# A change to a kernel

A Trainium2 kernel in raw Bass. Each change is traced through the code before it is run; then its result is given, and at the end why.

## The inputs

From the reference program:

~~~python
kernel_name = 'mk_prb_d1_jaxref_r8_654f49'
~~~

The reference program's inputs, by name, type and shape:

~~~text
L0_attn_x: float32 [2, 1024, 128]
L0_attn_Wq: float32 [128, 128]
L0_attn_Wk: float32 [128, 128]
L0_attn_Wv: float32 [128, 128]
L0_attn_Wo: float32 [128, 128]
L0_attn_lambda_q1: float32 [8]
L0_attn_lambda_k1: float32 [8]
L0_attn_lambda_q2: float32 [8]
L0_attn_lambda_k2: float32 [8]
L0_ffn_W1: float32 [128, 32]
L0_ffn_b1: float32 [32]
L0_ffn_W2: float32 [32, 8]
L0_ffn_b2: float32 [8]
L0_ffn_Wa: float32 [8, 128, 512]
L0_ffn_Wb: float32 [8, 512, 128]
~~~

## The kernel

This version passes the check below. Parts that the changes do not touch are left out, as marked.

~~~python
from contextlib import ExitStack
import math
import numpy as np
import concourse.bass as bass
from concourse import mybir
ALU = mybir.AluOpType
ACT = mybir.ActivationFunctionType
F32 = mybir.dt.float32
F32R = mybir.dt.float32r
I32 = mybir.dt.int32
AX = mybir.AxisListType
P = 128
BATCH, SEQ = 2, 1024
TOKENS = BATCH * SEQ
TILES = TOKENS // P
TB = SEQ // P
BANK = 512
CHUNKS = TOKENS // BANK
CB = SEQ // BANK
HEADS, SUBHEADS, DQ, DV = 8, 16, 8, 16
# ... lines 21 to 25 left out
QUAD = 32
GJ = P // QUAD
GB = SUBHEADS // GJ
GROUPS = BATCH * GB
PROD_ROWS = 3 * DQ
MAX_ROW = PROD_ROWS
ZONES, TOP_K, FF, ROUTER = 8, 3, 512, 32
FC = FF // P
PICKS = TOP_K * BATCH
UZ = CB * FC
UNITS = PICKS * UZ
H_LEAD = 3
H_BUFS = 4
# ... lines 39 to 46 left out
KQ_OWN, KQ_BUFS = 3, 5
LEAD_BANKS = 3
LEAD = UNITS * LEAD_BANKS // GJ
SLOTS = 2 * ALL_UNITS + 2 * GROUPS
MAX_STEPS = 116
# ... lines 52 to 58 stand in the diff
def half_slot(hx):
    return min(33 * hx + 44, SLOTS - 1)
def lead_slots(n):
    return [divmod(x, GJ) for x in range(n * LEAD_BANKS, (n + 1) * LEAD_BANKS)]
def lead_ring(t, k):
# ... lines 64 to 70 stand in the diff
        extra = (t % 8 == 2 and t > 2) + (t == QUADS - 1)
        for k in range(GJ + extra):
# ... lines 73 to 79 left out
def last_lead_slot(banks, steps=UNITS):
    t, k = lead_slots(steps - 1)[-1]
    return max(x for x in range(quad_slot(t) + k + 1) if SLOT_BANK[x] in banks)
# ... lines 83 to 86 left out
HEADS_AT = (MAX_STEPS + 4, MAX_STEPS + 5, ALL_STEPS - 3)
PLACE = (0, 2, 1, 3)
# ... lines 89 to 101 stand in the diff
        ps = ctx.enter_context(nc.psum_tensor("ps", [P, 8, BANK], F32))
        base = (nc.sbuf_base + 31) // 32 * 32
        ctx.enter_context(nc.sbuf_tensor("arena", [P, ARENA // 4], F32))
        def region(start, *parts):
            at, made = start, []
            for name, shape, dt in parts:
                made.append(nc.alloc_sbuf_tensor_at(name, shape, dt, offset=base + at))
# ... lines 109 to 115 stand in the diff
            ("V", [P, GROUPS * TB * 2 * QUAD], F32),
            ("xnH", [P, TOKENS], F32R), ("xnL", [P, TOKENS], F32R),
            ("Q", [P, KQ_OWN, SEQ], F32R), ("K", [P, KQ_OWN, SEQ], F32R),
            ("lam_in", [DQ, 4], F32), ("w1_in", [P, ROUTER], F32), ("b1_in", [ROUTER, 1], F32),
            ("w2_in", [ROUTER, ZONES], F32), ("b2_in", [1, ZONES], F32), ("eps", [P, 1], F32),
            ("stats", [P, TILES, 6], F32), ("mv", [P, TILES, 2], F32), ("rstd", [P, TILES], F32), ("shift", [P, TILES], F32),
# ... lines 122 to 128 stand in the diff
            ("tab", [P, 4, SEQ], F32),
            ("rope", [P, 2, BANK], F32))
# ... lines 131 to 138 stand in the diff
            ("wb_f", [P, 2, FF], F32), ("wbH", [P, 2, FF], F32R), ("wbL", [P, 2, FF], F32R),
            ("h", [P, HF_BUFS, BANK], F32), ("hH", [P, H_BUFS, BANK], F32R), ("hL", [P, H_BUFS, BANK], F32R),
# ... lines 141 to 145 left out
        assert r3b <= r3 and max(r4, r4b) <= ARENA, (ARENA, r1, r2, r3, r4, r4b)
        V = V1[:].rearrange("p (g t h d) -> p g t h d", g=GROUPS, t=TB, h=2)
# ... lines 148 to 153 stand in the diff
        k_scr = nc.dram_tensor("k_scr", (GROUPS, P, SEQ), F32, kind="Internal").ap()
        q_scr = nc.dram_tensor("q_scr", (GROUPS, P, SEQ), F32, kind="Internal").ap()
# ... lines 156 to 162 stand in the diff
            sem("scr_out"), sem("fill_out"), sem("qmax_in"), sem("out_done"))
        kq_in = [sem(f"kq_in{i}") for i in range(KQ_BUFS)]
        sp_waited, pool_waited = sem("sp_waited"), sem("pool_waited")
        fills, fills2 = sem("fills"), sem("fills2")
        zeros_done, warm, mv_done, sd_done, shift_done, xn_done, xa_done = sem("zeros_done"), sem("warm"), sem("mv_done"), sem("sd_done"), sem("shift_done"), sem("xn_done"), sem("xa_done")
        xt_done, xh_done, xl_done, id_done = sem("xt_done"), sem("xh_done"), sem("xl_done"), sem("id_done")
        wh_done, w_split = sem("wh_done"), sem("w_split")
        proj_done, rot_done, rope_done, ropeh_done, ropel_done = (
            sem("proj_done"), sem("rot_done"), sem("rope_done"), sem("ropeh_done"), sem("ropel_done"))
        v_done, v_out = sem("v_done"), sem("v_out")
        vt_ps, vt_done = sem("vt_ps"), sem("vt_done")
        pool_ps, pool_done, hid_ps, hid_sb, logit_ps, negl, expl, wsel, wb_ps, wbc_done = (
# ... lines 175 to 180 stand in the diff
        wbh_done, wb_split, h_done, hl_done = sem("wbh_done"), sem("wb_split"), sem("h_done"), sem("hl_done")
        g1_done, gelu_done, hs_free, z_out = sem("g1_done"), sem("gelu_done"), sem("hs_free"), sem("z_out")
        slot_made = [sem(f"made{j}") for j in range(GJ)]
        half_made, slot_read, neg_f_done, neg_high, neg_done = (
            sem("half_made"), sem("slot_read"), sem("neg_f_done"), sem("neg_high"), sem("neg_done"))
# ... lines 186 to 189 left out
        heads_ps, sq_done, ss_done, std_done, rcp_done, rms_done, an_done, ant_done, o_ps, o_done = (
            sem("heads_ps"), sem("sq_done"), sem("ss_done"), sem("std_done"), sem("rcp_done"), sem("rms_done"),
            sem("an_done"), sem("ant_done"), sem("o_ps"), sem("o_done"))
        block = ctx.enter_context(nc.Block())
        @block.sync
        def _(sp):
# ... lines 196 to 202 stand in the diff
                for half in range(2):
                    sp.dma_start(scr[half * GB:(half + 1) * GB].rearrange("g (j s r) t -> (g j) s r t", j=GJ, r=DQ)[:, 3],
                                 source).then_inc(fill_out, 16)
            sp.wait_ge(fills2, 1)
            fill_rows(k_scr, V1[:, 0:SEQ])
            sp.wait_ge(zeros_done, 1)
# ... lines 209 to 220 stand in the diff
            def raw_load(e, zone):
                sp.sem_inc(sp_waited, 1)
                sp.dma_start(wa_raw[:, e % 2, :], wa[zone]).then_inc(raw_in[e % 2], 16)
                sp.dma_start(wb_raw[:, e % 2, :], wb[zone]).then_inc(raw_in[e % 2], 16)
            def raw_next(e):
                sp.wait_ge(wa_split, e + 1)
                sp.sem_inc(sp_waited, 1)
                sp.wait_ge(wb_done, e + 1)
                raw_load(e + 2, zones[e + 2])
            def kq_load(i):
                sp.sem_inc(sp_waited, 1)
                sp.dma_start(Ks[i % KQ_BUFS].bitcast(F32), k_scr[i]).then_inc(kq_in[i % KQ_BUFS], 16)
                sp.dma_start(Qs[i % KQ_BUFS].bitcast(F32), q_scr[i]).then_inc(kq_in[i % KQ_BUFS], 16)
            def max_rows(hx):
                i, half = hx // 2, hx % 2
                sp.wait_ge(slot_read, half_slot(hx) + 1)
                for part, row in ((max_hl[0:16], MAX_ROW), (max_hl[16:32], MAX_ROW + 1)):
                    dst = Qs[i % KQ_BUFS][row:P:QUAD, half * BANK:(half + 1) * BANK].bitcast(F32)
# ... lines 239 to 266 stand in the diff
            sp.wait_ge(g1_done, UNITS)
            sp.sem_inc(sp_waited, 1)
            for i in range(KQ_OWN, KQ_BUFS):
# ... lines 270 to 285 left out
        def _(pool):
            nc.gpsimd.memset(eps[:], EPS).then_inc(fills, 1)
            nc.gpsimd.memset(V1[:], 1.0).then_inc(fills2, 1)
            pool.wait_ge(wh_done, 1)
# ... lines 290 to 300 stand in the diff
            def rope_add(m):
                pool.wait_ge(rot_done, 2 * (m + 1))
                if m >= 2:
# ... lines 304 to 323 stand in the diff
            def wb_zone_low(e):
                par = e % 2
                pool.wait_ge(wbh_done, e + 1)
                nc.gpsimd.tensor_tensor(wbL[:, par, :], wb_f[:, par, :], wbH[:, par, :], ALU.subtract).then_inc(wb_split, 1)
# ... lines 328 to 336 left out
            def h_low(n):
                pool.wait_ge(gelu_done, n + 1)
                pool.sem_inc(pool_waited, 1)
                pool.wait_ge(hs_free, n + 1)
# ... lines 341 to 363 stand in the diff
                if n % UZ == 5 and e < PICKS:
                    wb_zone_low(e)
# ... lines 366 to 391 left out
                    shares_of_rows(s // TB - 1)
        @block.scalar
# ... lines 394 to 399 stand in the diff
            nc.scalar.activation(lt[:, 7:8], eps[:], ACT.Sqrt).then_inc(warm, 1)
            act.wait_ge(w_arr, 16)
            nc.scalar.activation(wH[:], w_in[:], ACT.Copy).then_inc(wh_done, 1)
            def root(b):
                act.wait_ge(mv_done, TB * (b + 1))
                nc.scalar.activation(rstd[:, b * TB:(b + 1) * TB], mv[:, b * TB:(b + 1) * TB, 1], ACT.Sqrt,
                                     bias=eps[:, 0:1]).then_inc(sd_done, 1)
            def normal(b):
                act.wait_ge(shift_done, b + 1)
                for n in range(b * TB + FC, (b + 1) * TB):
                    nc.scalar.activation(XN[:, n, :], X[:, n, :], ACT.Identity, scale=rstd[:, n:n + 1],
                                         bias=shift[:, n:n + 1]).then_inc(xa_done, 1)
            def xn_high(c):
# ... lines 413 to 471 stand in the diff
                    act.wait_ge(hl_done, n + 1 - HF_BUFS)
                nc.scalar.activation(h[:, n % HF_BUFS, :], ps[:, 6 + n % 2, :], ACT.Gelu_apprx_tanh).then_inc(h_done, 1)
                act.wait_ge(hs_free, n + 1)
                nc.scalar.activation(hH[:, n % H_BUFS, :], ps[:, 6 + n % 2, :], ACT.Gelu_apprx_tanh).then_inc(gelu_done, 1)
            def wb_zone_high(e):
                act.wait_ge(wb_done, e + 1)
                nc.scalar.activation(wbH[:, e % 2, :], wb_f[:, e % 2, :], ACT.Copy).then_inc(wbh_done, 1)
            def sums_copy(c):
                act.wait_ge(hs_free, H_BUFS + sum_steps(c))
                nc.scalar.activation(zT[:, c * BANK:(c + 1) * BANK], ps[:, c, :], ACT.Copy).then_inc(z_out, 1)
# ... lines 482 to 492 stand in the diff
            def exps(n, par):
                for jj in range(2):
# ... lines 495 to 504 left out
            def roots(c, end):
                act.wait_ge(ss_done, end)
                nc.scalar.activation(sd[:, c:end, :], ss[:, c:end, :], ACT.Sqrt, scale=1.0 / DV,
                                     bias=epsc[:, 0:1]).then_inc(std_done, 1)
# ... lines 509 to 528 left out
        def _(dve):
# ... lines 530 to 535 left out
            def statistics(b):
                dve.wait_ge(x_in[b], 16)
                for n in range(b * TB, (b + 1) * TB):
                    last = nc.vector.bn_stats(stats[:, n, :], X[:, n, :])
# ... lines 540 to 543 left out
            def normal(b):
                r, v, t = rstd[:, b * TB:(b + 1) * TB], lnt[:, 0, :], lnt[:, 1, :]
                dve.wait_ge(sd_done, b + 1)
                link(nc.vector.reciprocal(r, r))
                link(nc.vector.tensor_scalar(v, mv[:, b * TB:(b + 1) * TB, 1], EPS, -0.5, ALU.add, ALU.mult))
                link(nc.vector.tensor_tensor(t, r, r, ALU.mult))
                link(nc.vector.tensor_tensor(t, t, v, ALU.mult))
                link(nc.vector.scalar_tensor_tensor(r, t, 1.5, r, ALU.add, ALU.mult))
                nc.vector.scalar_tensor_tensor(shift[:, b * TB:(b + 1) * TB], mv[:, b * TB:(b + 1) * TB, 0], -1.0, r,
                                               ALU.mult, ALU.mult).then_inc(shift_done, 1)
                for n in range(b * TB, b * TB + FC):
                    nc.vector.tensor_scalar(XN[:, n, :], X[:, n, :], mv[:, n, 0:1], rstd[:, n:n + 1],
                                            ALU.subtract, ALU.mult).then_inc(xn_done, 1)
            def xn_low(c):
# ... lines 558 to 569 stand in the diff
                    nc.vector.tensor_tensor(rot[:, m % ROT_BUFS, r, :], ps[:, proj_bank(k), :],
                                            tab[:, 2 * kind + r, c * BANK:(c + 1) * BANK],
# ... lines 572 to 590 stand in the diff
                if e >= 2:
                    dve.wait_ge(hs_free, H_BUFS + UZ * (e - 1))
                w = wbc[:, e:e + 1]
                nc.vector.tensor_scalar(wb_f[:, par, :], wb_raw[:, par, :], w, None, ALU.mult).then_inc(wb_done, 1)
# ... lines 595 to 601 stand in the diff
            eq = rt[:, 128:192].rearrange("b (e j) -> b e j", j=ZONES)
            tri = cst[0:BATCH, C_TRI:C_TRI + 64].rearrange("b (e j) -> b e j", j=ZONES)
# ... lines 604 to 613 left out
            at = rt[:, 64:64 + TOP_K * ZONES].rearrange("b (r e) -> b r e", e=ZONES)
# ... lines 615 to 622 left out
            nc.vector.tensor_scalar(pick[:], rt[:, 35:35 + TOP_K], ZONES - 1.0, None, ALU.min).then_inc(pick_done, 1)
            link(nc.vector.tensor_tensor(both[:, 0], at, rt[:, 16:24].unsqueeze(1).broadcast_to([BATCH, TOP_K, ZONES]),
                                         ALU.mult))
            link(nc.vector.tensor_reduce(rt[:, 32:32 + TOP_K], both[:, 0], AX.X, ALU.add))
            link(nc.vector.tensor_reduce(rt[:, 3:4], rt[:, 32:32 + TOP_K], AX.X, ALU.add))
# ... lines 628 to 641 stand in the diff
                nc.vector.tensor_reduce(part_max[:, tile // FC % 2, j * FC + tile % FC, sh:sh + 1],
                                        ps[:, SLOT_BANK[quad_slot(t) + k], :], AX.X, ALU.max).then_inc(slot_read, 1)
# ... lines 644 to 659 left out
            def lambdas():
# ... lines 661 to 674 left out
                nc.vector.scalar_tensor_tensor(comb[:], cst[:, C_E1:C_E1 + 2 * QUAD], nlc, comb[:],
                                               ALU.mult, ALU.add).then_inc(comb_done, 1)
# ... lines 677 to 682 stand in the diff
                if part == 0:
                    dve.wait_ge(a_out, a + 1)
# ... lines 685 to 738 left out
        def _(pe):
            mm = nc.tensor.matmul
            def keep_warm(n):
                for _ in range(n):
                    mm(ps[:, 7, :], Q[:, 1, 0:P], Q[:, 1, 0:BANK], start=True, stop=True)
# ... lines 744 to 746 left out
            def turn(c):
                pe.wait_ge(xa_done if c % CB else xn_done, FC * (c // CB + 1))
                for k in range(FC):
                    last = nc.tensor.transpose(ps[:, c, k * P:(k + 1) * P], XN[:, c * FC + k, :], ident)
                last.then_inc(xt_done, 1)
            def pool_sums(b):
                for n in range(b * TB, (b + 1) * TB):
                    last = mm(ps[:, 7, 96 + b:97 + b], XN[:, n, :], cst[:, C_ONE:C_ONE + 1], start=n == b * TB,
                              stop=n == (b + 1) * TB - 1)
                last.then_inc(pool_ps, 1)
            def three(o, lh, ll, rh, rl, start, stop):
                mm(o, lh, rh, start=start, stop=False)
                mm(o, lh, rl, start=False, stop=False)
                return mm(o, ll, rh, start=False, stop=stop)
# ... lines 761 to 832 stand in the diff
                c, f, par = chunk(n), n % FC, n // UZ % 2
                t = slice(c * BANK, (c + 1) * BANK)
# ... lines 835 to 837 left out
            def second(n):
                f = n % FC
                end = n // UZ % TOP_K == TOP_K - 1 and f == FC - 1
                par, f = n // UZ % 2, slice(f * P, (f + 1) * P)
                mm(ps[:, chunk(n), :], wbH[:, par, f], hH[:, n % H_BUFS, :], start=False, stop=False, skip_group_check=True)
# ... lines 843 to 856 stand in the diff
                if SLOT_BEFORE[x] is not None:
                    pe.wait_ge(slot_read, SLOT_BEFORE[x] + 1)
                elif SLOT_BANK[x] < CB:
                    pe.wait_ge(z_out, SLOT_BANK[x] + 1)
            def half_transpose(hx):
# ... lines 862 to 865 left out
                ring_free(x)
                nc.tensor.transpose(ps[0:32, SLOT_BANK[x], 0:P], neg_max[:, hx % 2, :].bitcast(F32), ident).then_inc(half_made, 1)
# ... lines 868 to 875 stand in the diff
                if k == GJ - 1 and t % TB == 2 and t > 2:
                    half_transpose(t // TB - 1)
            def heads_sum(c):
# ... lines 879 to 882 left out
                for g in range(GB):
# ... lines 884 to 886 left out
                    last = mm(o[:, :, g // 2, :], comb[:], U[:, a * HALF_U:(a + 1) * HALF_U], start=True, stop=True)
# ... lines 888 to 893 left out
            def probs_v(s, par):
                st = s % TB
                for k in range(GJ):
                    j = PLACE[k]
                    last = mm(ps[QUAD * j:QUAD * (j + 1), B_PV, :], Vg[:, par, st, j // 2, :], E[:, s % 2, k, :],
# ... lines 899 to 907 stand in the diff
                    if a % UZ == 0:
                        pe.wait_ge(wa_split, a // UZ + 1)
# ... lines 910 to 918 stand in the diff
                second(n)
            pe.wait_ge(qmax_in, 32)
            pe.wait_ge(slot_read, last_lead_slot((0, 1)) + 1)
            pe.sem_inc(e_free, 2)
# ... lines 923 to 964 left out
            def product(c, count):
                pe.wait_ge(ant_done, count)
                for k in range(FC):
                    last = mm(ps[:, O_BANK[c], k * P:(k + 1) * P], AnT[:, (c * FC + k) * P:(c * FC + k + 1) * P],
# ... lines 969 to 982 left out
def shape_constants():
    c = np.zeros((P, C_END), np.float32)
    r = np.arange(P)
    c[:, C_ID:C_ID + P] = np.eye(P)
    for j in range(GJ):
        for i in range(QUAD):
            c[QUAD * j + i, (C_E0 if j % 2 == 0 else C_E1) + (j // 2) * QUAD + i] = 1
    for b in range(BATCH):
        c[b, C_SEL + b * P:C_SEL + (b + 1) * P] = 1
# ... lines 992 to 998 stand in the diff
    sv = (np.arange(0, DQ, 2, dtype=np.float32) + np.float32(0.4 * DQ)) / np.float32(1.4 * DQ)
    scale = sv[None, :].astype(np.float64) ** ((pos - SEQ // 2) / 512.0)[:, None]
    scale = np.concatenate([scale, scale], axis=-1)
    sign = np.where(np.arange(DQ) % 2 == 0, -1.0, 1.0)[None, :]
# ... lines 1003 to 1014 stand in the diff
        "x": g["L0_attn_x"].reshape(TOKENS, P),
# ... lines 1016 to 1021 left out
        "b2": g["L0_ffn_b2"].reshape(1, ZONES),
# ... lines 1023 to 1028 stand in the diff
    nc = bacc.Bacc("TRN2", target_bir_lowering=False, num_devices=1)
    args = [nc.dram_tensor(k, v.shape, mybir.dt.from_np(v.dtype), kind="ExternalInput").ap() for k, v in arrays.items()]
# ... lines 1031 to 1034 left out
~~~

## The check

Each version is built for the chip and then run in the instruction-level simulator with its race detector on. The run must end, and the outputs must be finite and agree with the reference within bounds. A version can fail by a data race, a semaphore race, a deadlock, NaN or inf, wrong values, a read of memory that it has not written, or a refusal by the build. The simulator fills memory that was never written with NaN and refuses most reads of bytes that still belong to an earlier tile.

## Change 1, to the kernel above

~~~diff
--- before.py
+++ after.py
@@ -52,7 +52,7 @@
 NB = BANK // QUAD
 HALF_U = NB * DV
 ARENA = 206 * 1024
-C_ID, C_E0, C_E1, C_SEL, C_TRI, C_PLACE, C_ZONE, C_ONE, C_END = 0, 128, 192, 256, 512, 576, 600, 624, 752
+C_ID, C_E0, C_E1, C_SEL, C_TRI, C_PLACE, C_ZONE, C_ONE, C_K1, C_END = 0, 128, 192, 256, 512, 576, 600, 624, 752, 753
 RING, B_PV = (4, 5, 7), 6
 def quad_slot(t):
     return 4 * t + max(0, (t - 3) // 8)
@@ -64,7 +64,7 @@
     if t >= LEAD:
         return RING
     n = (GJ * t + k) // LEAD_BANKS
-    return (4, 5, 2, 3) if n < 22 else (4, 5, 3, 0) if n < 26 else (4, 5, 0, 1)
+    return (4, 5, 2) if n < 22 else (4, 5, 0) if n < 26 else (4, 5, 0, 1)
 def ring_tables():
     banks, before, last = [], [], {}
     for t in range(QUADS):
@@ -89,13 +89,20 @@
 TAIL_ORDER = (0, 1, 3, 2)
 HEADS_BANK = RING + (0,)
 O_BANK = (1, 2, 3, B_PV)
+PROJ = ((0, 0), (1, 0), (1, 1), (0, 1), (0, 2), (0, 3), (1, 2), (1, 3))
+PROJ_BANK = ((4, 5), (6, 0), (1, 4), (5, 6))
+STRIP_BANK = (0, 0, 1, 1)
+X_BANK = 3
+V_BANK = (2, 3, X_BANK, X_BANK)
+BESIDE = {0: ("value", 2), 1: ("turn", 2), 2: ("value", 3), 3: ("turn", 3)}
+BESIDE.update({5 + 2 * k: ("project", 8 + k) for k in range(8)})
 def proj_bank(k):
-    return 4 + (k % 3 if k < 14 else k % 2)
+    return PROJ_BANK[k // 2][k % 2] if k < 8 else X_BANK
 def sum_steps(c):
     return UZ * TOP_K * (c // CB + 1) - FC * (CB - 1 - c % CB)
 def strip(j):
     return slice(QUAD * j, QUAD * (j + 1))
-def build(nc, x, wqkv, wo, lam, w1, b1, w2, b2, wa, wb, consts, tables, out):
+def build(nc, x, wqkv, wo, lam, w1, b1, w2, b2, wa, wb, consts, strips, tables, out):
     with ExitStack() as ctx:
         def sem(name):
             return ctx.enter_context(nc.semaphore(name))
@@ -109,7 +116,7 @@
                 at += (4 * math.prod(shape[1:]) + 31) // 32 * 32
             return made, at
         (X, cst, wo_in, identR, XN, V1, xnH, xnL, Q, K, lam_in, w1_in, b1_in, w2_in, b2_in, eps, stats, mv, rstd, shift,
-         ss, sd, pooled, hid, rt, wbc, pick, lam_p, lam_e, lt, epsc, limit, lnt, comb, part_max, neg_f, neg_max, max_hl), r1 = region(
+         ss, sd, pooled, hid, rt, wbc, pick, lam_p, lam_e, lt, epsc, limit, lnt, comb, sel, part_max, neg_f, neg_max, max_hl), r1 = region(
             0,
             ("X", [P, TILES, P], F32), ("cst", [P, C_END], F32), ("wo_in", [P, P], F32),
             ("identR", [P, P], F32R), ("XN", [P, TILES, P], F32),
@@ -122,7 +129,7 @@
             ("ss", [P, CHUNKS, QUAD], F32), ("sd", [P, CHUNKS, QUAD], F32), ("pooled", [P, BATCH], F32), ("hid", [ROUTER, BATCH], F32), ("rt", [BATCH, 256], F32),
             ("wbc", [P, PICKS], F32), ("pick", [BATCH, TOP_K], I32), ("lam_p", [DQ, 2], F32), ("lam_e", [P, 2], F32),
             ("lt", [P, 8], F32), ("epsc", [P, 1], F32), ("limit", [P, 1], F32), ("lnt", [P, 2, TB], F32), ("comb", [P, 2 * QUAD], F32),
-            ("part_max", [P, 2, 16, 2], F32), ("neg_f", [P, 2, 16], F32),
+            ("sel", [QUAD, 4, P], F32R), ("part_max", [P, 2, 16, 2], F32), ("neg_f", [P, 2, 16], F32),
             ("neg_max", [P, 2, 2 * 16], F32R), ("max_hl", [2 * 16, 2, P], F32R))
         (tab, rope), r2 = region(
             r1,
@@ -131,8 +138,7 @@
         (ropeH, ropeL, w_in, wH, wL), r3 = region(
             r2, ("ropeH", [P, 2, SEQ], F32R), ("ropeL", [P, 2, SEQ], F32R),
             ("w_in", [P, 5, P], F32), ("wH", [P, 5, P], F32R), ("wL", [P, 5, P], F32R))
-        (zT, Vg), r3b = region(
-            r2, ("zT", [P, TOKENS], F32), ("Vg", [P, 2, TB, 2, QUAD], F32))
+        (Vg,), r3b = region(r2, ("Vg", [P, 2, TB, 2, QUAD], F32))
         (wa_raw, wb_raw, waH, waL, wb_f, wbH, wbL, h, hH, hL, rot, vT), r4 = region(
             r3, ("wa_raw", [P, 2, FF], F32), ("wb_raw", [P, 2, FF], F32),
             ("waH", [P, 2, FF], F32R), ("waL", [P, 2, FF], F32R),
@@ -148,6 +154,7 @@
         ident = cst[:, C_ID:C_ID + P]
         ones = cst[:, C_ONE:C_ONE + P]
         RES = XN
+        zT = XN[:].rearrange("p n d -> p (n d)")
         Qs = [Q[:, i, :] for i in range(KQ_OWN)] + [xnH[:, 0:SEQ], xnL[:, 0:SEQ]]
         Ks = [K[:, i, :] for i in range(KQ_OWN)] + [xnH[:, SEQ:], xnL[:, SEQ:]]
         sq = [V1[:, k * BANK:(k + 1) * BANK] for k in range(2)]
@@ -156,7 +163,7 @@
         def products(th):
             return AT[:, th, :].rearrange("p (k c) -> p k c", c=QUAD)[:, :, 0:DV]
         x_in = [sem(f"x_in{b}") for b in range(BATCH)]
-        c_in, w_arr, s_in = sem("c_in"), sem("w_arr"), sem("s_in")
+        c_in, w_arr, s_in, sel_in = sem("c_in"), sem("w_arr"), sem("s_in"), sem("sel_in")
         tab_in = [sem("tab_q"), sem("tab_k")]
         raw_in = [sem(f"raw_in{i}") for i in range(2)]
         scr_out, fill_out, qmax_in, out_done = (
@@ -175,6 +182,8 @@
             sem("pool_ps"), sem("pool_done"), sem("hid_ps"), sem("hid_sb"), sem("logit_ps"),
             sem("negl"), sem("expl"), sem("wsel"), sem("wb_ps"), sem("wbc_done"))
         pick_done = sem("pick_done")
+        strip_ps, strip_out = sem("strip_ps"), sem("strip_out")
+        sel_done = sem("sel_done")
         lam_prod, lam_ps, lam_exp, comb_done = sem("lam_prod"), sem("lam_ps"), sem("lam_exp"), sem("comb_done")
         dch = sem("dch")
         wah_done, wa_split, wb_done = sem("wah_done"), sem("wa_split"), sem("wb_done")
@@ -196,7 +205,6 @@
             for b in range(BATCH):
                 sp.dma_start(X[:, b * TB:(b + 1) * TB, :],
                              x[b * SEQ:(b + 1) * SEQ, :].rearrange("(n p) d -> p n d", p=P)).then_inc(x_in[b], 16)
-            sp.wait_ge(x_in[1], 16)
             for kind in range(2):
                 sp.dma_start(tab[:, 2 * kind:2 * kind + 2, :], tables[:, 2 * kind:2 * kind + 2, :]).then_inc(tab_in[kind], 16)
             def fill_rows(scr, source):
@@ -209,12 +217,13 @@
             fill_rows(q_scr, Q[:, 1, :].bitcast(F32))
             def scratch(n):
                 b, kind = n // 2, n % 2
-                sp.wait_ge(ropel_done, CB * (n + 1))
+                sp.wait_ge(ropel_done, (4, 3, 6, 8)[n])
+                g0 = 1 if b == 0 else 0
                 for part, places in ((ropeH, ((0, 1), (0, 2))[kind]), (ropeL, ((2,), (1,))[kind])):
                     for s in places:
-                        dst = (q_scr, k_scr)[kind][b * GB:(b + 1) * GB].rearrange(
+                        dst = (q_scr, k_scr)[kind][b * GB + g0:(b + 1) * GB].rearrange(
                             "g (j s r) t -> (g j) s r t", j=GJ, r=DQ)[:, s]
-                        sp.dma_start(dst, part[:, n % 2, :].bitcast(F32)).then_inc(scr_out, 16)
+                        sp.dma_start(dst, part[g0 * GJ * DQ:, n % 2, :].bitcast(F32)).then_inc(scr_out, 16)
             def picked(e):
                 b, place = e // TOP_K, e % TOP_K
                 return sp.value_load(pick[b:b + 1, place:place + 1], min_val=0, max_val=ZONES - 1)
@@ -239,28 +248,28 @@
                     sp.dma_start(dst.rearrange("j (t c) -> j t c", c=P), part[:, half, :].bitcast(F32)).then_inc(qmax_in, 16)
                 sp.wait_ge(qmax_in, 32 * (hx + 1))
                 sp.sem_inc(sp_waited, 1)
+            sp.wait_ge(pick_done, 2)
+            zones = [picked(0)]
+            raw_load(0, zones[0])
+            zones += [picked(1)]
+            raw_load(1, zones[1])
+            scratch(1)
+            sp.wait_ge(scr_out, 48)
             scratch(0)
-            sp.wait_ge(scr_out, 48)
-            scratch(1)
-            sp.wait_ge(pick_done, 2)
-            zones = [picked(0), picked(1)]
-            raw_load(0, zones[0])
-            raw_load(1, zones[1])
+            zones += [picked(e) for e in range(2, PICKS)]
             sp.wait_ge(fill_out, 64)
             sp.sem_inc(sp_waited, 1)
             sp.wait_ge(scr_out, 48 * 2)
-            kq_load(0)
-            zones += [picked(e) for e in range(2, PICKS)]
             for i in range(1, KQ_OWN):
                 kq_load(i)
             raw_next(0)
+            raw_next(1)
             scratch(2)
             sp.wait_ge(scr_out, 48 * 3)
-            raw_next(1)
+            raw_next(2)
+            max_rows(0)
             scratch(3)
             sp.wait_ge(scr_out, 48 * 4)
-            raw_next(2)
-            max_rows(0)
             raw_next(3)
             for hx in range(1, 4):
                 max_rows(hx)
@@ -290,11 +299,12 @@
             nc.gpsimd.tensor_tensor(wL[:], w_in[:], wH[:], ALU.subtract).then_inc(w_split, 1)
             def wa_zone(e):
                 par = e % 2
-                pool.wait_ge(raw_in[par], 32 * (e // 2 + 1))
-                if e >= 2:
-                    pool.wait_ge(g1_done, UZ * (e - 1))
-                    pool.sem_inc(pool_waited, 1)
-                nc.gpsimd.tensor_copy(waH[:, par, :], wa_raw[:, par, :]).then_inc(wah_done, 1)
+                if e:
+                    pool.wait_ge(raw_in[par], 32 * (e // 2 + 1))
+                    if e >= 2:
+                        pool.wait_ge(g1_done, UZ * (e - 1))
+                        pool.sem_inc(pool_waited, 1)
+                    nc.gpsimd.tensor_copy(waH[:, par, :], wa_raw[:, par, :]).then_inc(wah_done, 1)
                 pool.wait_ge(wah_done, e + 1)
                 nc.gpsimd.tensor_tensor(waL[:, par, :], wa_raw[:, par, :], waH[:, par, :],
                                         ALU.subtract).then_inc(wa_split, 1)
@@ -304,20 +314,13 @@
                     pool.wait_ge(ropel_done, m - 1)
                 nc.gpsimd.tensor_tensor(rope[:, m % 2, :], rot[:, m % ROT_BUFS, 0, :], rot[:, m % ROT_BUFS, 1, :],
                                         ALU.add).then_inc(rope_done, 1)
-            def rope_high(m):
-                n, c = m // CB, m % CB
-                pool.wait_ge(rope_done, m + 1)
-                if c == 0:
+            def rope_low(m):
+                kind, c = PROJ[m]
+                n, c = 2 * (c // CB) + kind, c % CB
+                pool.wait_ge(ropeh_done, m + 1)
+                if m >= 4 and c == 0:
                     pool.sem_inc(pool_waited, 1)
-                    pool.wait_ge(scr_out, 48 * (n - 1))
-                nc.gpsimd.tensor_copy(ropeH[:, n % 2, c * BANK:(c + 1) * BANK],
-                                      rope[:, m % 2, :]).then_inc(ropeh_done, 1)
-            def rope_low(m):
-                n, c = m // CB, m % CB
-                pool.wait_ge(ropeh_done, m + 1)
-                if n >= 2 and c == 0:
-                    pool.sem_inc(pool_waited, 1)
-                    pool.wait_ge(scr_out, 48 * (n - 1))
+                    pool.wait_ge(scr_out, 48 * 2)
                 nc.gpsimd.tensor_tensor(ropeL[:, n % 2, c * BANK:(c + 1) * BANK], rope[:, m % 2, :],
                                         ropeH[:, n % 2, c * BANK:(c + 1) * BANK],
                                         ALU.subtract).then_inc(ropel_done, 1)
@@ -341,23 +344,23 @@
                 nc.gpsimd.tensor_tensor(hL[:, n % H_BUFS, :], h[:, n % HF_BUFS, :], hH[:, n % H_BUFS, :],
                                         ALU.subtract).then_inc(hl_done, 1)
             rope_add(0)
-            for m in range(1, 4):
-                rope_add(m)
-                rope_low(m - 1)
+            rope_add(1)
+            rope_low(0)
+            rope_low(1)
+            rope_add(2)
+            rope_add(3)
+            rope_low(2)
+            wa_zone(0)
             rope_low(3)
-            rope_add(4)
-            rope_low(4)
-            wa_zone(0)
-            rope_add(5)
-            rope_low(5)
-            wa_zone(1)
             wb_zone_low(0)
             for n in range(UNITS):
                 h_low(n)
-                if n in (3, 7):
-                    rope_add(6 + n // FC)
-                    rope_high(6 + n // FC)
-                    rope_low(6 + n // FC)
+                if n == 1:
+                    wa_zone(1)
+                if n in (9, 13, 17, 21):
+                    rope_add(4 + (n - 9) // 4)
+                if n in (11, 15, 19, 23):
+                    rope_low(4 + (n - 11) // 4)
                 e = n // UZ + 1
                 if e >= 2 and n % UZ == 2 and e < PICKS:
                     wa_zone(e)
@@ -394,6 +397,7 @@
         def _(act):
             act.dma_start(cst[:], consts).then_inc(c_in, 16)
             act.dma_start(w_in[:], wqkv).then_inc(w_arr, 16)
+            act.dma_start(h[0:QUAD, 0, :], strips).then_inc(sel_in, 16)
             for dst, src in ((w1_in, w1), (b1_in, b1), (w2_in, w2), (b2_in, b2), (lam_in, lam), (wo_in, wo)):
                 act.dma_start(dst[:], src).then_inc(s_in, 16)
             act.wait_ge(fills, 1)
@@ -413,59 +417,70 @@
                 act.wait_ge(xt_done, c + 1)
                 nc.scalar.activation(xnH[:, c * BANK:(c + 1) * BANK], ps[:, c, :], ACT.Copy).then_inc(xh_done, 1)
             def rope_high(m):
-                n, c = m // CB, m % CB
+                kind, c = PROJ[m]
+                n, c = 2 * (c // CB) + kind, c % CB
                 act.wait_ge(rope_done, m + 1)
-                if n >= 2 and c == 0:
-                    act.wait_ge(scr_out, 48 * (n - 1))
+                if m >= 4 and c == 0:
+                    act.wait_ge(scr_out, 48 * 2)
                 nc.scalar.activation(ropeH[:, n % 2, c * BANK:(c + 1) * BANK], rope[:, m % 2, :],
                                      ACT.Copy).then_inc(ropeh_done, 1)
+            def strip_evacuate(m):
+                kind, c = PROJ[m]
+                act.wait_ge(strip_ps, m + 1)
+                dst, src = (Qs, Ks)[kind][0][:, c * BANK:(c + 1) * BANK], ps[:, STRIP_BANK[m], :]
+                if kind:
+                    nc.scalar.activation(dst, src, ACT.Identity, bias=cst[:, C_K1:C_K1 + 1]).then_inc(strip_out, 1)
+                else:
+                    nc.scalar.activation(dst, src, ACT.Copy).then_inc(strip_out, 1)
             def values_turn(c):
                 act.wait_ge(vt_ps, c + 1)
                 if c >= 2:
                     act.wait_ge(v_done, c - 1)
-                nc.scalar.activation(vT[:, c % 2, :], ps[:, c, :], ACT.Copy).then_inc(vt_done, 1)
+                nc.scalar.activation(vT[:, c % 2, :], ps[:, V_BANK[c], :], ACT.Copy).then_inc(vt_done, 1)
             def values_out(c):
                 act.wait_ge(v_done, c + 1)
                 for k in range(FC):
                     last = nc.scalar.activation(
                         V[:, c // CB * GB:(c // CB + 1) * GB, (c % CB) * FC + k, :, 0:DV],
-                        ps[:, c, k * P:(k + 1) * P].rearrange("p (g h d) -> p g h d", g=GB, h=2), ACT.Copy)
+                        ps[:, V_BANK[c], k * P:(k + 1) * P].rearrange("p (g h d) -> p g h d", g=GB, h=2), ACT.Copy)
                 last.then_inc(v_out, 1)
+            act.wait_ge(c_in, 16)
+            nc.scalar.activation(identR[:], ident, ACT.Copy).then_inc(id_done, 1)
+            act.wait_ge(sel_in, 16)
+            nc.scalar.activation(sel[:].rearrange("p k m -> p (k m)"), h[0:QUAD, 0, :], ACT.Copy).then_inc(sel_done, 1)
             root(0)
-            act.wait_ge(c_in, 16)
             normal(0)
             xn_high(0)
             xn_high(1)
             root(1)
+            act.wait_ge(lam_ps, 1)
+            nc.scalar.activation(lam_e[:], ps[:, 3, 0:2], ACT.Exp).then_inc(lam_exp, 1)
             normal(1)
-            rope_high(0)
             xn_high(2)
             xn_high(3)
-            rope_high(1)
+            rope_high(0)
             act.wait_ge(pool_ps, BATCH)
             nc.scalar.activation(pooled[:], ps[:, 7, 96:96 + BATCH], ACT.Copy, scale=1.0 / SEQ).then_inc(pool_done, 1)
             act.wait_ge(hid_ps, 1)
             act.wait_ge(s_in, 16 * 6)
             nc.scalar.activation(hid[:], ps[0:ROUTER, 7, 8:8 + BATCH], ACT.Tanh, bias=b1_in[:, 0:1]).then_inc(hid_sb, 1)
-            rope_high(2)
-            act.wait_ge(lam_ps, 1)
-            nc.scalar.activation(lam_e[:], ps[:, 7, 32:34], ACT.Exp).then_inc(lam_exp, 1)
             act.wait_ge(negl, 1)
             nc.scalar.activation(rt[:, 8:16], ps[0:BATCH, 7, 16:16 + ZONES], ACT.Exp, bias=rt[:, 0:1]).then_inc(expl, 1)
-            rope_high(3)
+            rope_high(1)
             values_turn(0)
             values_turn(1)
+            strip_evacuate(0)
+            nc.scalar.activation(lt[:, 4:5], eps[:], ACT.Gelu_apprx_tanh).then_inc(warm, 1)
             act.wait_ge(fills2, 1)
             act.wait_ge(fill_out, 64)
             values_out(0)
             values_out(1)
-            nc.scalar.activation(identR[:], ident, ACT.Copy).then_inc(id_done, 1)
-            rope_high(4)
-            values_turn(2)
-            values_turn(3)
-            values_out(2)
-            values_out(3)
-            rope_high(5)
+            rope_high(2)
+            strip_evacuate(1)
+            rope_high(3)
+            act.wait_ge(raw_in[0], 32)
+            nc.scalar.activation(waH[:, 0, :], wa_raw[:, 0, :], ACT.Copy).then_inc(wah_done, 1)
+            strip_evacuate(2)
             def gelu(n):
                 act.wait_ge(g1_done, n + 1)
                 if n >= HF_BUFS:
@@ -482,11 +497,18 @@
             wb_zone_high(0)
             for n in range(UNITS):
                 gelu(n)
+                if n == 0:
+                    strip_evacuate(3)
+                if n in (0, 2):
+                    values_turn(2 + n // 2)
+                if n in (1, 3):
+                    values_out(2 + n // 2)
+                if n in (10, 14, 18, 22):
+                    rope_high(4 + (n - 10) // 4)
                 if n % UZ == 5 and n // UZ + 1 < PICKS:
                     wb_zone_high(n // UZ + 1)
                 for c in range(CHUNKS - 1):
                     if n == sum_steps(c) + 2:
-                        act.wait_ge(scr_out, 48 * 2 * BATCH)
                         sums_copy(c)
             nc.scalar.activation(lt[:, 6:7], eps[:], ACT.Exp).then_inc(warm, 1)
             sums_copy(CHUNKS - 1)
@@ -558,12 +580,13 @@
                 dve.wait_ge(xh_done, c + 1)
                 nc.vector.tensor_tensor(xnL[:, c * BANK:(c + 1) * BANK], ps[:, c, :],
                                         xnH[:, c * BANK:(c + 1) * BANK], ALU.subtract).then_inc(xl_done, 1)
-            def rotary(m):
-                kind, c = (m // CB) % 2, m % CB
-                for r in range(2):
+            def rotary(m, parts=(0, 1)):
+                kind, c = PROJ[m]
+                c = c % CB
+                for r in parts:
                     k = 2 * m + r
                     dve.wait_ge(proj_done, k + 1)
-                    if m % CB == 0 and r == 0 and m < 2 * CB:
+                    if m < 2 and r == 0:
                         dve.wait_ge(tab_in[kind], 16)
                     if m >= ROT_BUFS:
                         dve.wait_ge(rope_done, m - ROT_BUFS + 1)
@@ -572,19 +595,18 @@
                                             ALU.mult).then_inc(rot_done, 1)
             statistics(0)
             moments(0)
+            dve.wait_ge(s_in, 16 * 6)
+            nc.vector.tensor_tensor(lam_p[:], lam_in[:, 0:4:2], lam_in[:, 1:4:2], ALU.mult).then_inc(lam_prod, 1)
             normal(0)
             statistics(1)
             xn_low(0)
             moments(1)
             xn_low(1)
+            normal(1)
             rotary(0)
-            normal(1)
+            xn_low(2)
             rotary(1)
-            xn_low(2)
             xn_low(3)
-            dve.wait_ge(s_in, 16 * 6)
-            nc.vector.tensor_tensor(lam_p[:], lam_in[:, 0:4:2], lam_in[:, 1:4:2], ALU.mult).then_inc(lam_prod, 1)
-            rotary(2)
             def wb_zone(e):
                 par = e % 2
                 dve.wait_ge(raw_in[par], 32 * (e // 2 + 1))
@@ -595,7 +617,6 @@
             dve.wait_ge(logit_ps, 1)
             nc.vector.tensor_reduce(rt[:, 0:1], ps[0:BATCH, 7, 16:16 + ZONES], AX.X, ALU.max,
                                     negate=True).then_inc(negl, 1)
-            rotary(3)
             dve.wait_ge(expl, 1)
             e_, p_ = rt[:, 8:16], rt[:, 16:24]
             gt = rt[:, 64:128].rearrange("b (e j) -> b e j", j=ZONES)
@@ -628,14 +649,12 @@
             link(nc.vector.reciprocal(rt[:, 4:5], rt[:, 3:4]))
             nc.vector.tensor_scalar(rt[:, 48:48 + TOP_K], rt[:, 32:32 + TOP_K], rt[:, 4:5], None,
                                     ALU.mult).then_inc(wsel, 1)
-            rotary(4)
+            rotary(2)
             dve.wait_ge(wb_ps, 1)
             nc.vector.tensor_copy(wbc[:], ps[:, 7, 64:64 + PICKS]).then_inc(wbc_done, 1)
             dve.wait_ge(wbc_done, 1)
-            rotary(5)
+            rotary(3)
             wb_zone(0)
-            for m in range(6, 8):
-                rotary(m)
             def reduce_slot(t, k):
                 tile, sh, j = t // 2, t % 2, PLACE[k]
                 dve.wait_ge(slot_made[j], t + 1)
@@ -677,6 +696,9 @@
             for n in range(UNITS):
                 for t, k in lead_slots(n):
                     reduce_slot(t, k)
+                kind, at = BESIDE.get(n, (None, 0))
+                if kind == "project":
+                    rotary(at // 2, (at % 2,))
                 if n % UZ == 2 and n // UZ + 1 < PICKS:
                     wb_zone(n // UZ + 1)
             def query_rows(a, th, part):
@@ -761,72 +783,85 @@
             pe.wait_ge(w_split, 1)
             def project(k):
                 m, r = k // 2, k % 2
-                kind, c = (m // CB) % 2, (m // (2 * CB)) * CB + m % CB
+                kind, c = PROJ[m]
                 pe.wait_ge(xl_done, c + 1)
-                if k >= 3:
-                    pe.wait_ge(rot_done, k - 2 + (k >= 14))
+                if 5 <= k < 8:
+                    pe.wait_ge(rot_done, k - 4)
+                elif k == 8:
+                    pe.wait_ge(v_out, CHUNKS)
+                elif k > 8:
+                    pe.wait_ge(rot_done, k)
                 t = slice(c * BANK, (c + 1) * BANK)
                 three(ps[:, proj_bank(k), :], wH[:, 2 * kind + r, :], wL[:, 2 * kind + r, :], xnH[:, t], xnL[:, t],
                       True, True).then_inc(proj_done, 1)
+            def strip_rows(m):
+                kind, c = PROJ[m]
+                pe.wait_ge(ropel_done, m + 1)
+                if m in (0, 2):
+                    pe.wait_ge(rot_done, 4 + m // 2)
+                else:
+                    pe.wait_ge(strip_out, m)
+                if m == 0:
+                    pe.wait_ge(sel_done, 1)
+                t = slice(c * BANK, (c + 1) * BANK)
+                mm(ps[:, STRIP_BANK[m], :], sel[:, 2 * kind, :], ropeH[0:QUAD, kind, t], start=True, stop=False)
+                mm(ps[:, STRIP_BANK[m], :], sel[:, 2 * kind + 1, :], ropeL[0:QUAD, kind, t], start=False,
+                   stop=True).then_inc(strip_ps, 1)
             def values(c):
-                pe.wait_ge(xl_done, c + 1)
+                pe.wait_ge(xl_done, max(c, V_BANK[c]) + 1)
+                if c >= 2:
+                    pe.wait_ge(v_out, c)
                 t = slice(c * BANK, (c + 1) * BANK)
-                three(ps[:, c, :], wH[:, 4, :], wL[:, 4, :], xnH[:, t], xnL[:, t], True, True).then_inc(vt_ps, 1)
+                three(ps[:, V_BANK[c], :], wH[:, 4, :], wL[:, 4, :], xnH[:, t], xnL[:, t], True, True).then_inc(vt_ps, 1)
             def values_turn(c):
                 pe.wait_ge(vt_done, c + 1)
                 for k in range(FC):
-                    last = nc.tensor.transpose(ps[:, c, k * P:(k + 1) * P], vT[:, c % 2, k * P:(k + 1) * P], ident)
+                    last = nc.tensor.transpose(ps[:, V_BANK[c], k * P:(k + 1) * P], vT[:, c % 2, k * P:(k + 1) * P], ident)
                 last.then_inc(v_done, 1)
             turn(0)
             turn(1)
-            keep_warm(4)
+            pe.wait_ge(lam_prod, 1)
+            mm(ps[:, 3, 0:2], cst[0:DQ, C_ONE:C_ONE + P], lam_p[:], start=True, stop=True).then_inc(lam_ps, 1)
             pool_sums(0)
             pe.wait_ge(w_split, 1)
-            for k in range(4):
-                project(k)
+            project(0)
+            project(1)
+            project(2)
             turn(2)
+            project(3)
+            pe.wait_ge(lam_exp, 1)
             turn(3)
             pool_sums(1)
             project(4)
-            project(5)
             pe.wait_ge(pool_done, 1)
             pe.wait_ge(s_in, 16 * 6)
             mm(ps[0:ROUTER, 7, 8:8 + BATCH], w1_in[:], pooled[:], start=True, stop=True).then_inc(hid_ps, 1)
-            project(6)
-            pe.wait_ge(lam_prod, 1)
+            project(5)
             pe.wait_ge(hid_sb, 1)
-            mm(ps[:, 7, 32:34], cst[0:DQ, C_ONE:C_ONE + P], lam_p[:], start=True, stop=True).then_inc(lam_ps, 1)
-            pe.wait_ge(lam_exp, 1)
             mm(ps[0:BATCH, 7, 16:16 + ZONES], hid[:], w2_in[:], start=True, stop=False)
             mm(ps[0:BATCH, 7, 16:16 + ZONES], cst[0:1, C_ONE:C_ONE + BATCH], b2_in[:], start=False,
                stop=True).then_inc(logit_ps, 1)
-            project(7)
             values(0)
             values(1)
-            project(8)
-            project(9)
+            strip_rows(0)
+            project(6)
+            project(7)
             values_turn(0)
             values_turn(1)
-            project(10)
-            values(2)
-            values(3)
             pe.wait_ge(wsel, 1)
             for b in range(BATCH):
                 last = mm(ps[:, 7, 64 + b * TOP_K:64 + (b + 1) * TOP_K], cst[0:BATCH, C_SEL + b * P:C_SEL + (b + 1) * P],
                           rt[:, 48:48 + TOP_K], start=True, stop=True)
             last.then_inc(wb_ps, 1)
-            project(11)
-            project(12)
-            values_turn(2)
-            values_turn(3)
-            pe.wait_ge(v_out, CB)
+            strip_rows(1)
+            strip_rows(2)
             pe.wait_ge(id_done, 1)
             def start_sum(c):
                 t = slice(c * BANK, (c + 1) * BANK)
                 mm(ps[:, c, :], identR[:], xnH[:, t], start=True, stop=False, skip_group_check=True)
                 return mm(ps[:, c, :], identR[:], xnL[:, t], start=False, stop=False, skip_group_check=True)
-            start_sum(0)
-            start_sum(1).then_inc(hs_free, H_BUFS)
+            pe.wait_ge(strip_out, 2)
+            start_sum(0).then_inc(hs_free, H_BUFS)
             def chunk(n):
                 return CB * (n // (UZ * TOP_K)) + n % UZ // FC
             def first(n):
@@ -843,14 +878,12 @@
                 mm(ps[:, chunk(n), :], wbL[:, par, f], hH[:, n % H_BUFS, :], start=False, stop=False, skip_group_check=True)
                 mm(ps[:, chunk(n), :], wbH[:, par, f], hL[:, n % H_BUFS, :], start=False, stop=end,
                    skip_group_check=True).then_inc(hs_free, 1)
-            for k in range(13, 16):
-                project(k)
-            pe.wait_ge(rot_done, 12)
-            pe.wait_ge(v_out, CHUNKS)
+            pe.wait_ge(rot_done, 8)
             pe.wait_ge(wa_split, 1)
             first(0)
             pe.wait_ge(wbc_done, 1)
             first(1)
+            strip_rows(3)
             pe.wait_ge(gelu_done, 1)
             first(2)
             def ring_free(x):
@@ -868,8 +901,11 @@
             def max_slot(t, k):
                 tile, sh, j = t // 2, t % 2, PLACE[k]
                 g, x = tile // TB, quad_slot(t) + k
-                if tile % TB == 0 and sh == 0 and k == 0:
-                    pe.wait_ge(kq_in[g % KQ_BUFS], 32 * (g // KQ_BUFS + 1))
+                if g == 0:
+                    if k == 0 and t in (0, 1, TB):
+                        pe.wait_ge(strip_out, (2, 3, 4)[(0, 1, TB).index(t)])
+                elif tile % TB == 0 and sh == 0 and k == 0:
+                    pe.wait_ge(kq_in[g % KQ_BUFS], 32 * (g // KQ_BUFS + (1 if g % KQ_BUFS else 0)))
                 ring_free(x)
                 mm(ps[:, SLOT_BANK[x], :], Qs[g % KQ_BUFS][strip(j), tile % TB * P:(tile % TB + 1) * P],
                    Ks[g % KQ_BUFS][strip(j), sh * BANK:(sh + 1) * BANK], start=True, stop=True).then_inc(slot_made[j], 1)
@@ -899,9 +935,15 @@
                               start=(st == 0), stop=(st == TB - 1), skip_group_check=True)
                 last.then_inc(e_free, 1)
             for n in range(UNITS):
+                if n == 1:
+                    pe.wait_ge(strip_out, 4)
+                    start_sum(1)
                 for c in range(CB, CHUNKS):
                     if n == UZ * TOP_K + (c - CB) * FC:
-                        pe.wait_ge(slot_read, last_lead_slot((c,)) + 1)
+                        if c == X_BANK:
+                            pe.wait_ge(rot_done, 16)
+                        else:
+                            pe.wait_ge(slot_read, last_lead_slot((c,)) + 1)
                         start_sum(c)
                 a = n + H_LEAD
                 if a < UNITS:
@@ -910,9 +952,16 @@
                     pe.wait_ge(gelu_done, n + H_LEAD - 1)
                     first(a)
                 if n == 0:
-                    pe.wait_ge(rot_done, 4 * BATCH * CB)
+                    pe.wait_ge(v_out, CB)
                 for t, k in lead_slots(n):
                     max_slot(t, k)
+                kind, at = BESIDE.get(n, (None, 0))
+                if kind == "value":
+                    values(at)
+                elif kind == "turn":
+                    values_turn(at)
+                elif kind == "project":
+                    project(at)
                 if n % UZ == 0:
                     pe.wait_ge(wb_split, n // UZ + 1)
                 pe.wait_ge(hl_done, n + 1)
@@ -992,7 +1041,14 @@
     c[0:BATCH, C_PLACE:C_ZONE] = np.repeat(np.arange(TOP_K), ZONES)
     c[0:BATCH, C_ZONE:C_ONE] = np.tile(np.arange(ZONES), TOP_K)
     c[0:BATCH, C_TRI:C_TRI + 64] = (np.arange(ZONES)[None, :] < np.arange(ZONES)[:, None]).reshape(-1)
-    c[:, C_ONE:] = 1
+    c[:, C_ONE:C_K1] = 1
+    c[:, C_K1] = r % QUAD >= PROD_ROWS
+    strips = np.zeros((QUAD, 4, P), np.float32)
+    for j in range(GJ):
+        for i in range(DQ):
+            for kind, places in ((0, (0, 1)), (1, (2,)), (2, (0, 2)), (3, (1,))):
+                for at in places:
+                    strips[DQ * j + i, kind, QUAD * j + DQ * at + i] = 1
     inv_freq = np.float32(1) / np.float32(10000) ** (np.arange(0, DQ, 2, dtype=np.float32) / np.float32(DQ))
     pos = np.arange(SEQ, dtype=np.float32)
     freqs = np.repeat(pos[:, None] * inv_freq[None, :], 2, axis=-1).astype(np.float64)
@@ -1003,12 +1059,12 @@
     q = scale * DQ ** -0.5
     t = np.stack([np.cos(freqs) * q, np.sin(freqs) * sign * q, np.cos(freqs) / scale, np.sin(freqs) * sign / scale])
     t = np.tile(t.transpose(2, 0, 1), (SUBHEADS, 1, 1)).astype(np.float32)
-    return c, np.ascontiguousarray(t)
+    return c, strips, np.ascontiguousarray(t)
 def kernel(**inputs):
     import concourse.bacc as bacc
     from concourse.bass_utils import run_bass_kernel_spmd
     g = {k: np.asarray(v) for k, v in inputs.items()}
-    consts, tables = shape_constants()
+    consts, strips, tables = shape_constants()
     swap = np.arange(P) ^ 1
     wq, wk, wv = g["L0_attn_Wq"], g["L0_attn_Wk"], g["L0_attn_Wv"]
     arrays = {
@@ -1023,6 +1079,7 @@
         "wa": g["L0_ffn_Wa"],
         "wb": g["L0_ffn_Wb"].reshape(ZONES, FC, P, P).transpose(0, 2, 1, 3).reshape(ZONES, P, FF),
         "consts": consts,
+        "strips": strips.reshape(QUAD, 4 * P),
         "tables": tables,
     }
     arrays = {f"in_{k}": np.ascontiguousarray(v) for k, v in arrays.items()}
~~~

### Trace

1. The diff, in order.
   - Constants: `C_K1` column 752. The lead ring drops bank 3. New `PROJ`, `PROJ_BANK`, `STRIP_BANK`, `V_BANK` (2,3,3,3) and `BESIDE`.
   - Memory: adds `sel` (2048 bytes); `zT` becomes a view of `XN`; `Vg` moves to the start of the `ropeH` bytes.
   - Semaphores: `sel_in`, `sel_done`, `strip_ps`, `strip_out`.
   - SP: new `scratch` order and counts, group 0 omitted, `kq_load(0)` gone, `raw_next`/`max_rows` reordered.
   - Pool: new `wa_zone(0)` and rope order, with rope work at units 9 to 23.
   - ACT: `strips` load, `sel`, `strip_evacuate`, `waH` zone 0, and values and rope work inside the unit loop.
   - DVE: `lam_prod` earlier, rotary halves inside the loop.
   - PE: new projection order, `strip_rows`, split `start_sum`, work placed by `BESIDE`.
   - Host: `strips` and `C_K1` tables.

2. Space. `cst` goes from 3008 to 3040 bytes and `sel` adds 2048, so `r1` grows 2080. Summed parts give r1 = 85088, r2 = 105568, r3 = 129632. `r3b` = 105568 + 4096, below r3. `HF_BUFS` and `ROT_BUFS` are left out, so the r4 total cannot be formed; the growth is small.

3. Do the scratch counts match `PROJ`? Query b0 is m = 0, 3 (count 4), key b0 is m = 1, 2 (count 3), query b1 is m = 4, 5 (6), key b1 is m = 6, 7 (8). `(4, 3, 6, 8)[n]` agrees. `ropeH`/`ropeL` slot n % 2 is reused at m = 4 and m = 6 after `scr_out` 96, and SP reaches 96 before issuing `scratch(2)`. This closes.

4. Group 0 strips. `sel` column sets (0,1), (2), (0,2), (1) are the places that `scratch` uses. Other rows of Q are 0, and K rows from 24 of each quadrant get bias 1 from `C_K1`. `h[0:QUAD, 0, :]` is filled by the DMA and read after `sel_in` 16. The first-slot waits for t = 0, 1, 8 are `strip_out` 2, 3, 4: m = 0 and 1, then key chunk 1 (m = 2), then query chunk 1 (m = 3). They match.

5. Banks before the loop. project 3 uses bank 0 after `xl_done` 1. project 4 uses bank 1 after `xl_done` 2. project 5, 6, 7 reuse banks 4, 5, 6 after `rot_done` 1, 2, 3, whose readers are k = 0, 1, 2. `strip_rows(0)` uses bank 0 after `rot_done` 4, and `strip_rows(2)` bank 1 after 5. `values(0)` and `values(1)` use banks 2 and 3 after `xl_done` 3 and 4. The lambda product in bank 3 is read before `lam_exp`, which PE awaits before `turn(3)`. All ordered.

6. Does the prologue progress? PE reaches `strip_rows(0)` needing `ropel_done` 1. Pool runs `rope_add(0)`, `rope_add(1)` (rot_done 4, projections 0 to 3 already issued) and `rope_low(0)`. DVE does `rotary(1)` before the router chain. ACT does `rope_high(0)`, the router steps, `rope_high(1)`, `values_turn(0)`, `values_turn(1)`, `strip_evacuate(0)`. PE, Pool and DVE between them supply these. `waH` zone 0 comes after `raw_in[0]` 32; Pool's `wa_zone(0)` then waits for `wah_done` 1. No cycle up to the unit loop.

7. The unit loop on ACT. Each `gelu(n)` raises `gelu_done` once. Trip 0 is:
   - `gelu(0)`, giving `gelu_done` = 1;
   - `strip_evacuate(3)`, waiting for `strip_ps` 4;
   - `values_turn(2)`, because `if n in (0, 2): values_turn(2 + n // 2)`. It begins `act.wait_ge(vt_ps, c + 1)`, that is `vt_ps` >= 3.

   `gelu(1)` comes only in trip 1, after that wait on the same ACT stream.

8. Who brings `vt_ps` to 3? Only `values(c)` on PE raises it. `values(0)` and `values(1)` run in the prologue, giving 2. `values(2)` comes from `BESIDE[0] = ("value", 2)`, in PE trip n = 0.

9. Where in PE trip 0? Before the loop, PE issues `first(0)`, `first(1)`, `strip_rows(3)`, waits for `gelu_done` 1 and issues `first(2)`. In trip 0, a = 0 + `H_LEAD` = 3, below UNITS = 48. `pe.wait_ge(gelu_done, n + H_LEAD - 1)` asks for `gelu_done` >= 2, then `first(3)`, then the lead slots, and only after them `kind, at = BESIDE.get(n, (None, 0))` and `values(2)`.

10. Could that wait be conditional or lie after `values(2)`? The two hunks place `if a < UNITS:` at old line 907 and the wait at old line 910. The lines between are the `a % UZ == 0` test and its `wa_split` wait, printed in the kernel. The wait stands directly under `if a < UNITS:` and ahead of the `BESIDE` block. Its value agrees with the banks: `first(3)` reuses bank 7, read by `gelu(1)`.

11. The state is therefore: PE waits for `gelu_done` 2, which needs `gelu(1)`. ACT waits for `vt_ps` 3, which needs PE's `values(2)`. Does another engine raise either? Pool only waits on `gelu_done` in `h_low`, and `vt_ps` has no other printed incrementer. The Trainium skill's architecture page gives each engine its own program counter and instruction stream, so neither wait can be passed over. The cycle does not depend on timing.

12. The same shape repeats. ACT trip 1 would wait in `values_out(2)` for `v_done` 3, whose PE `values_turn(2)` follows a wait for `gelu_done` 3. ACT trip 2 would wait for `vt_ps` 4 while PE waits for `gelu_done` 4.

13. Remaining places. `project(8)` waits for `v_out` 4, later projections wait for the preceding `rot_done`, and `start_sum(3)` waits for `rot_done` 16. Bank 0 enters the ring at unit 22 behind `z_out` 1; `sums_copy(0)` needs `hs_free` 24, given by `second(19)`, so that is no second cycle. `kq_in[0]` for group 5 asks for 32, matching the missing first load. The `zT`/`RES` overlap in `XN` has its deciding lines left out.

14. Weighing: the only fault found is certain on every schedule and is met in the first unit. The forecast is a deadlock between PE and ACT, with Pool, DVE and SP then left waiting behind them.

Verdict before the run: it deadlocks (chance of passing: 4 in 100).

### Result

The version deadlocked.

~~~text
DeadlockException: Deadlock detected!
simulate(): machine quiescent with 23 timeline(s) still parked — deadlock:
  core 0 I-2157: parked on SemWait { wait: SyncWait { sync_type: semaphore, id: 175, ant_name: Some("made0"), wait_mode: sem_ge_imm, wait_value: Some(1), wait_reg: None }, receive_overhead_ns: 7 }
  core 0 I-226: parked on SemWait { wait: SyncWait { sync_type: semaphore, id: 165, ant_name: Some("wa_split"), wait_mode: sem_ge_imm, wait_value: Some(2), wait_reg: None }, receive_overhead_ns: 0 }
  core 0 I-3600: parked on SemWait { wait: SyncWait { sync_type: semaphore, id: 172, ant_name: Some("gelu_done"), wait_mode: sem_ge_imm, wait_value: Some(2), wait_reg: None }, receive_overhead_ns: 29 }
[cut]
~~~

## Trying a fix

Steps 7 to 12 found this fault. `gelu_done` at 2 is the count in step 9; `made0` at 1 is the first lead slot, never issued by PE. `wa_split` at 2 is `raw_next(1)` on SP, behind Pool's `h_low(1)`. A repair must put each ACT wait after `gelu(n + 1)`.

~~~diff
--- before.py
+++ after.py
@@ -500,8 +500,8 @@
                 if n == 0:
                     strip_evacuate(3)
-                if n in (0, 2):
+                if n in (1, 3):
                     values_turn(2 + n // 2)
-                if n in (1, 3):
-                    values_out(2 + n // 2)
+                if n in (2, 4):
+                    values_out(1 + n // 2)
                 if n in (10, 14, 18, 22):
                     rope_high(4 + (n - 10) // 4)
~~~

PE trips 0 to 3 ask for `gelu_done` 2 to 5; ACT now meets their products in trips 1 to 4, after `gelu(1)` to `gelu(4)`. `values(3)` gets `v_out` 3 from trip 2, and `project(8)` gets `v_out` 4 from trip 4. The rope, strip and `z_out` waits recount without a cycle. The remaining risk is a race the deadlock hid, in `Vg` over `ropeH` or `zT` over `XN`, whose users are partly left out. Chance of passing: 77 in 100.

The patched version passed the check.

The run confirms that the delayed ACT calls end the circular wait; the patched version was not run on a chip. It cures the fault, adds no semaphore wait, and leaves PE, `BESIDE` and the change's interleaving alone. Each ACT call comes one unit later. "A repair must" is false: the `BESIDE` block on PE could instead go ahead of `pe.wait_ge(gelu_done, n + H_LEAD - 1)`, which is untested.

## Why change 1 failed

A wait in an in-order stream can be met only if its increment does not itself depend on work behind that wait. The rule comes from the code's issue order. Before the change, `values(2)`, `values(3)` and their transposes were issued by PE ahead of the unit loop, and ACT's `values_turn` and `values_out` calls also stood ahead of its first `gelu`. The Trainium skill's page on debugging hangs lists unsatisfiable semaphore waits as a cause, so a chip would hang too.

The trace in hindsight. Steps 7 to 9 decided it, with step 10 ruling out a conditional wait. The cycles of step 12 also hold by count, but the failing run never reached them; the same edit removes them, since ACT now follows each "value" and "turn" entry of `BESIDE` one unit later. The recount gives r1 = 85088, r2 = 105568, r3 = 129632, and 24 for `hs_free` at `second(19)`. Step 2's r4 total and step 13's `zT`/`RES` overlap rested on left-out lines. The failing run got past the `ARENA` assertion, so the r4 total fits, and the patched version passed with the same layout and the same `zT` view, so neither was a fault that this check finds.

To carry over. When work on two engines is interleaved into loops by trip number, write each stream's waits and increments in issue order, and check that no engine waits for work that another engine places behind a wait for something the first engine issues only later, directly or through a third engine. Here the later work was one trip away.
